# A change to a kernel

A Trainium2 kernel in raw Bass. Each change is traced through the code before it is run; then its result is given, and at the end why.

## The inputs

From the reference program:

~~~python
kernel_name = 'mk_decoder_postln_d1_seqx_r4_3c2bed'
~~~

The reference program's inputs, by name, type and shape:

~~~text
x: float32 [1, 2048, 256]
ctx_1024: float32 [1, 1601, 256]
L0_attn_W_in: float32 [256, 256]
L0_attn_b_in: float32 [256]
L0_attn_log_A: float32 [16, 16]
L0_attn_B_p: float32 [16, 16]
L0_attn_C_p: float32 [16, 16]
L0_attn_W_out: float32 [256, 256]
L0_attn_b_out: float32 [256]
L0_attn_gamma: float32 [256]
L0_attn_beta: float32 [256]
L0_xattn_Wq: float32 [256, 512]
L0_xattn_Wk: float32 [256, 512]
L0_xattn_Wv: float32 [256, 512]
L0_xattn_Wo: float32 [512, 256]
L0_xattn_bo: float32 [256]
L0_ffn_router_w: float32 [16, 256]
L0_ffn_gate_up_proj: float32 [16, 256, 512]
L0_ffn_down_proj: float32 [16, 256, 256]
L0_ffn_shared_gate_w: float32 [1024, 256]
L0_ffn_shared_up_w: float32 [1024, 256]
L0_ffn_shared_down_w: float32 [256, 1024]
~~~

## The kernel

This version passes the check below. Parts that the changes do not touch are left out, as marked.

~~~python
from contextlib import ExitStack
import concourse.bass as bass
from concourse import mybir
F32 = mybir.dt.float32
F32R = mybir.dt.float32r
I32 = mybir.dt.int32
ALU = mybir.AluOpType
ACT = mybir.ActivationFunctionType
AX = mybir.AxisListType
P = 128
S, D = 2048, 256
TILES = S // P
DK = D // P
KEYS = 1601
KEYS_PAD = 1602
KT = (KEYS + P - 1) // P
LAST = KEYS - (KT - 1) * P
HEADS, DH = 8, 64
HID = HEADS * DH
PAIRS = HEADS // 2
QC = 512
CHUNKS = S // QC
QT = QC // P
EPS = 1e-5
TILE_U = 2 * QT
KC = [(0, 402), (402, 400), (802, 400), (1202, 400)]
def before_attention(nc, io, mem):
    K1, K2, V, ident = mem["K1"], mem["K2"], mem["V"], mem["ident"]
    with ExitStack() as ctx:
        def sb(name, shape, dt=F32):
            return ctx.enter_context(nc.sbuf_tensor(name, shape, dt))
        def sem(name):
            return ctx.enter_context(nc.semaphore(name))
        xT = sb("xT", [P, DK, S])
        z = xT[:, :, :].rearrange("p k (a n) -> p (k a) n", n=D)
        state = sb("state", [P, DK, S])
        xring = sb("xring", [P, 2, 4, D])
        w_in = sb("w_in", [P, DK, D])
        w_out = sb("w_out", [P, DK, D])
        ctxT = sb("ctxT", [P, DK, KEYS_PAD])
        wk = sb("wk", [P, DK, HID])
        wv = sb("wv", [P, DK, HID])
        cols = sb("cols", [P, 4, DK])
        rows = mem["x1"]
        decay = sb("decay", [P, 3, DK])
        bB = sb("bB", [P, DK])
        stats = sb("stats", [P, 4, 2, 6])
        mv = sb("mv", [P, 2, TILES, 2])
        ve = sb("ve", [P, 2, TILES])
        rstd = sb("rstd", [P, 2, TILES])
        mhalf = sb("mhalf", [P, 4])
        shift = sb("shift", [P, TILES])
        wq0 = sb("wq0", [P, DK, P])
        x1Tb = w_in[:, :, :].rearrange("p k (a n) -> p a k n", n=P)
        x1T, Q1, mxp, nm = mem["x1T"], mem["Q1"][0], mem["mxp"], mem["nm"]
        banks = [ctx.enter_context(nc.psum_tensor(f"bank_a{i}", [P, 512], F32)) for i in range(8)]
        d_x = [sem(f"d_xT{c}") for c in range(4)]
        d_win, d_rows = sem("d_win"), sem("d_rows")
        d_ident = sem("d_ident")
        d_ctx, d_wv = sem("d_ctx"), sem("d_wv")
        d_xring = [sem(f"d_xring{i}") for i in range(2)]
        d_dup, d_dup0 = sem("d_dup"), sem("d_dup0")
        d_x1 = sem("d_x1")
        d_x1T = [sem(f"d_x1T{i}") for i in range(2)]
        prep = sem("prep")
        a_exp = sem("a_exp")
        p_in, a_u, v_scan = sem("p_in"), sem("a_u"), sem("v_scan")
        p_out, v_z = sem("p_out"), sem("v_z")
        v_link = sem("v_link")
        v_mv1, v_mv2 = sem("v_mv1"), sem("v_mv2")
        g_const, g_link, g_xb, g_rstd1, g_rstd2 = sem("g_const"), sem("g_link"), sem("g_xb"), sem("g_rstd1"), sem("g_rstd2")
        v_b = sem("v_b")
        p_k, a_khi, v_klo = sem("p_k"), sem("a_khi"), sem("v_klo")
        p_v, a_v = sem("p_v"), sem("a_v")
        p_t, a_t = sem("p_t"), sem("a_t")
        g_x1b = sem("g_x1b")
        v_shift2, a_x1 = sem("v_shift2"), sem("a_x1")
        p_q0, a_q0, v_q0 = sem("p_q0"), sem("a_q0"), sem("v_q0")
        p_mx0, v_mx0, v_nm0 = sem("p_mx0"), sem("v_mx0"), sem("v_nm0")
        G = TILES // 4
        kunits = [(p, j) for p in range(PAIRS) for j in range(len(KC))]
        kv = ([("k", n) for n in range(4)] + [("v", n) for n in range(8)] + [("k", n) for n in range(4, 8)]
              + [u for n in range(4) for u in (("k", 8 + 2 * n), ("k", 9 + 2 * n), ("v", 8 + n))]
              + [("v", n) for n in range(12, KT)])
        PIECES = TILE_U * len(KC)
        THREE_FROM = 22
        def slots(out=None, key=None, val=None, norm_b=None, shifts=None, norm_c=None, tr=None, query=None, piece=None,
                  low=None):
            def do(f, n, end):
                if f and 0 <= n < end:
                    f(n)
            pieces = iter(range(PIECES))
            for t in range(len(kv) + 4):
                do(out, t, TILES)
                do(norm_b, t - 5, TILES)
                if t % 4 == 1:
                    do(shifts, (t - 9) // 4, G)
                do(norm_c, t - 10, TILES)
                do(tr, t - 12, TILES)
                if t == 16:
                    do(query, 0, 1)
                if t > 16:
                    do(piece, next(pieces, -1), PIECES)
                if t < len(kv):
                    kind, u = kv[t]
                    do(key if kind == "k" else val, u, 16)
                if t > 16:
                    do(piece, next(pieces, -1), PIECES)
                if t < len(kv) and kv[t][0] == "k":
                    do(low, kv[t][1], 16)
                if t >= THREE_FROM:
                    do(piece, next(pieces, -1), PIECES)
        block = ctx.enter_context(nc.Block())
        @block.sync
        def _(sp):
            sp.dma_start(w_in[:], io["w_inT"].rearrange("(k p) n -> p k n", p=P)).then_inc(d_win, 16)
            sp.dma_start(cols[:], io["cols"]).then_inc(d_win, 16)
            for c in range(4):
                sp.dma_start(xT[:, :, c * 512:(c + 1) * 512],
                             io["xT"].rearrange("(k p) n -> p k n", p=P)[:, :, c * 512:(c + 1) * 512]).then_inc(d_x[c], 16)
            sp.dma_start(w_out[:], io["w_outT"].rearrange("(k p) n -> p k n", p=P)).then_inc(d_rows, 16)
            for i, n in enumerate(("b_out", "gamma", "beta", "bo")):
                sp.dma_start(rows[:, i, :], io[n].partition_broadcast(P)).then_inc(d_rows, 16)
            sp.dma_start(wk[:], io["wk"].rearrange("(k p) n -> p k n", p=P)).then_inc(d_ctx, 16)
            sp.dma_start(ctxT[:], io["ctxT"].rearrange("(k p) n -> p k n", p=P)).then_inc(d_ctx, 16)
            def load_x(g):
                sp.dma_start(xring[:, g % 2], io["x"].rearrange("(t p) n -> p t n", p=P)[:, 4 * g:4 * g + 4, :]
                             ).then_inc(d_xring[g % 2], 16)
            load_x(0)
            sp.dma_start(wv[:], io["wv"].rearrange("(k p) n -> p k n", p=P)).then_inc(d_wv, 16)
            load_x(1)
            sp.dma_start(ident[:], io["ident"]).then_inc(d_ident, 16)
            sp.dma_start(wq0[:], io["wq"].rearrange("(k p) n -> p k n", p=P)[:, :, 0:P]).then_inc(d_ident, 16)
            def repeat_keys(p):
                sp.wait_ge(a_khi, 2 * len(KC) * (p + 1))
                for h in (2 * p, 2 * p + 1):
                    sp.dma_start(K1[DH:P, h, :].bitcast(F32), K1[0:DH, h, :].bitcast(F32)
                                 ).then_inc(d_dup if p else d_dup0, 16)
            def store_x1b(g):
                sp.wait_ge(g_x1b, g + 1)
                sp.dma_start(io["x1b"].rearrange("(t p) n -> p t n", p=P)[:, 4 * g:4 * g + 4, :],
                             z[:, 4 * g:4 * g + 4, :]).then_inc(d_x1, 16)
            repeat_keys(0)
            for g in (2, 3):
                sp.wait_ge(v_b, 4 * (g - 1))
                load_x(g)
            store_x1b(0)
            repeat_keys(1)
            for g in range(1, G):
                store_x1b(g)
            repeat_keys(2)
            repeat_keys(3)
            sp.wait_ge(d_x1, 16 * G)
            sp.wait_ge(d_dup, 16 * (HEADS - 2))
        @block.gpsimd
        def _(pool):
            pool.memset(mhalf[:], -0.5).then_inc(g_const, 1)
            pool.wait_ge(g_const, 1)
            pool.memset(K2[DH:DH + 1, :, :].bitcast(F32), 1.0).then_inc(g_const, 1)
            pool.wait_ge(g_const, 2)
            pool.wait_ge(d_rows, 80)
            links = [0]
            def link(ins):
                links[0] += 1
                ins.then_inc(g_link, 1)
                pool.wait_ge(g_link, links[0])
            def xb(g):
                pool.wait_ge(d_xring[g % 2], 16 * (g // 2 + 1))
                for t in range(4):
                    ins = pool.tensor_tensor(xring[:, g % 2, t], xring[:, g % 2, t], rows[:, 2, :], ALU.add)
                    ins.then_inc(g_xb, 1)
            def inverse(n, g, ready, done):
                pool.wait_ge(ready, 4 * (g + 1))
                link(pool.tensor_scalar(ve[:, n, 4 * g:4 * g + 4], mv[:, n, 4 * g:4 * g + 4, 1], EPS, None, ALU.add))
                pool.tensor_tensor(rstd[:, n, 4 * g:4 * g + 4], ve[:, n, 4 * g:4 * g + 4], mhalf[:], ALU.pow
                                   ).then_inc(done, 1)
            def x1b(g):
                pool.wait_ge(p_t, 4 * (g + 1))
                pool.wait_ge(a_x1, 4 * (g + 1))
                for t in range(4 * g, 4 * g + 4):
                    ins = pool.tensor_tensor(z[:, t, :], z[:, t, :], rows[:, 3, :], ALU.add)
                ins.then_inc(g_x1b, 1)
            def first(g):
                inverse(0, g, v_mv1, g_rstd1)
            def second(g):
                inverse(1, g, v_mv2, g_rstd2)
            for step, g in ((xb, 0), (xb, 1), (first, 0), (first, 1), (second, 0), (xb, 2), (first, 2), (second, 1),
                            (xb, 3), (first, 3), (x1b, 0), (second, 2), (x1b, 1), (second, 3), (x1b, 2), (x1b, 3)):
                step(g)
        @block.scalar
        def _(act):
            act.wait_ge(d_win, 32)
            act.activation(decay[:, 0], cols[:, 1], ACT.Exp).then_inc(a_exp, 1)
            act.wait_ge(prep, 3)
            for n in range(8):
                c, e = n // 2, n % 2
                act.wait_ge(p_in, n + 1)
                act.activation(state[:, e, c * 512:(c + 1) * 512], banks[n % 2][:], ACT.Identity,
                               bias=bB[:, e:e + 1], scale=cols[:, 2, e:e + 1]).then_inc(a_u, 1)
            def key_high(n):
                p, j = kunits[n]
                k0, kn = KC[j]
                act.wait_ge(p_k, n + 1)
                for h in range(2):
                    act.activation(K1[0:DH, 2 * p + h, k0:k0 + kn], banks[4 + n % 2][DH * h:DH * h + DH, 0:kn],
                                   ACT.Copy).then_inc(a_khi, 1)
            def value(n):
                rows_n = P if n < KT - 1 else LAST
                act.wait_ge(p_v, n + 1)
                act.activation(V[0:rows_n, n, :], banks[6 + n % 2][0:rows_n, :], ACT.Copy).then_inc(a_v, 1)
            def transposed(t):
                act.wait_ge(p_t, t + 1)
                if t < QT:
                    act.activation(x1T[:, :, t * P:(t + 1) * P], banks[t % 2][:, 0:D].rearrange("p (k n) -> p k n", k=DK),
                                   ACT.Copy).then_inc(a_t, 1)
                    return
                if t >= QT + 2:
                    act.wait_ge(d_x1T[t % 2], 16 * ((t - QT) // 2))
                act.activation(x1Tb[:, t % 2], banks[t % 2][:, 0:D].rearrange("p (k n) -> p k n", k=DK),
                               ACT.Copy).then_inc(a_t, 1)
                act.wait_ge(a_t, t + 1)
                act.dma_start(io["x1T"].rearrange("(k p) n -> p k n", p=P)[:, :, t * P:(t + 1) * P],
                              x1Tb[:, t % 2]).then_inc(d_x1T[t % 2], 16)
            def norm_c(t):
                if t % 4 == 0:
                    act.wait_ge(v_shift2, t // 4 + 1)
                act.activation(z[:, t], z[:, t], ACT.Identity, bias=shift[:, t:t + 1], scale=rstd[:, 1, t:t + 1]
                               ).then_inc(a_x1, 1)
            def query_high(_):
                act.wait_ge(p_q0, 1)
                for h in range(2):
                    act.activation(Q1[0:DH, h], banks[2][DH * h:DH * h + DH, :], ACT.Copy).then_inc(a_q0, 1)
            slots(key=key_high, val=value, norm_c=norm_c, tr=transposed, query=query_high)
            act.wait_ge(d_x1T[0], 16 * (TILES - QT) // 2)
            act.wait_ge(d_x1T[1], 16 * (TILES - QT) // 2)
        @block.vector
        def _(dve):
            links = [0]
            def link(ins):
                links[0] += 1
                ins.then_inc(v_link, 1)
                dve.wait_ge(v_link, links[0])
            dve.wait_ge(d_win, 32)
            dve.wait_ge(a_exp, 1)
            dve.tensor_tensor(bB[:], cols[:, 0], cols[:, 2], ALU.mult).then_inc(prep, 1)
            dve.tensor_scalar(decay[:, 1], decay[:, 0], 1.0, None, ALU.add).then_inc(prep, 1)
            dve.wait_ge(prep, 2)
            dve.reciprocal(decay[:, 2], decay[:, 1]).then_inc(prep, 1)
            dve.wait_ge(d_rows, 80)
            for k in range(DK):
                dve.tensor_scalar(w_out[:, k], w_out[:, k], cols[:, 3, k:k + 1], None, ALU.mult).then_inc(prep, 1)
            dve.wait_ge(prep, 3)
            for n in range(8):
                c, e = n // 2, n % 2
                dve.wait_ge(a_u, n + 1)
                if c:
                    dve.wait_ge(v_scan, n - 1)
                u = state[:, e, c * 512:(c + 1) * 512]
                dve.tensor_tensor_scan(u, decay[:, 2, e:e + 1].to_broadcast([P, 512]), u,
                                       state[:, e, c * 512 - 1:c * 512] if c else 0.0,
                                       ALU.mult, ALU.add).then_inc(v_scan, 1)
            def key_low(n):
                p, j = kunits[n]
                k0, kn = KC[j]
                dve.wait_ge(a_khi, 2 * (n + 1))
                for h in range(2):
                    dve.tensor_tensor(K2[0:DH, 2 * p + h, k0:k0 + kn], banks[4 + n % 2][DH * h:DH * h + DH, 0:kn],
                                      K1[0:DH, 2 * p + h, k0:k0 + kn].bitcast(F32), ALU.subtract).then_inc(v_klo, 1)
            def norm_a(t):
                if t == 0:
                    dve.wait_ge(d_rows, 80)
                dve.wait_ge(p_out, t + 1)
                dve.tensor_tensor(z[:, t], banks[2 + t % 2][:, 0:D], rows[:, 0, :], ALU.add).then_inc(v_z, 1)
                dve.wait_ge(v_z, t + 1)
                link(dve.bn_stats(stats[:, t % 4, 0, :], z[:, t]))
                dve.bn_aggr(mv[:, 0, t], stats[:, t % 4, 0, :]).then_inc(v_mv1, 1)
            def norm_b(t):
                if t % 4 == 0:
                    dve.wait_ge(g_rstd1, t // 4 + 1)
                dve.wait_ge(g_xb, t + 1)
                link(dve.scalar_tensor_tensor(z[:, t], z[:, t], mv[:, 0, t, 0:1], rows[:, 1, :], ALU.subtract, ALU.mult))
                dve.scalar_tensor_tensor(z[:, t], z[:, t], rstd[:, 0, t:t + 1], xring[:, (t // 4) % 2, t % 4],
                                         ALU.mult, ALU.add).then_inc(v_b, 1)
                dve.wait_ge(v_b, t + 1)
                link(dve.bn_stats(stats[:, t % 4, 1, :], z[:, t]))
                dve.bn_aggr(mv[:, 1, t], stats[:, t % 4, 1, :]).then_inc(v_mv2, 1)
            def shifts(g):
                dve.wait_ge(g_rstd2, g + 1)
                tiles = slice(4 * g, 4 * g + 4)
                dve.scalar_tensor_tensor(shift[:, tiles], mv[:, 1, tiles, 0], -1.0, rstd[:, 1, tiles], ALU.mult, ALU.mult
                                         ).then_inc(v_shift2, 1)
            def query_low(_):
                for h in range(2):
                    dve.wait_ge(a_q0, h + 1)
# ... lines 295 to 306 left out
        def _(pe):
# ... lines 308 to 364 left out
            def piece(n):
# ... lines 366 to 368 left out
                if n == 0:
                    pe.wait_ge(v_q0, 2)
                    pe.wait_ge(d_dup0, 32)
                if n >= 2:
                    pe.wait_ge(v_mx0, n - 1)
# ... lines 374 to 376 left out
STEP_MX = 1 + 2 * QT * len(KC)
CHUNK_MISC = 2 * PAIRS + 2
G_ADDS = KT - 1
DIVS = 8
LAST_V = (3, 5, 7, 9, 11, 12)
SEED = 1
DIVIDE_AFTER = (2, 4, 6, 9, 12, 15, 18, 21)
OUTPUT_AT = (9, 11)
RESIDUAL_AFTER = [3 * (t - 1) for t in OUTPUT_AT]
RING = 4
def attention(nc, io, mem):
    K1, K2, V, ident = mem["K1"], mem["K2"], mem["V"], mem["ident"]
    x1T, mxp, nm = mem["x1T"], mem["mxp"], mem["nm"]
    with ExitStack() as ctx:
        def sb(name, shape, dt=F32):
            return ctx.enter_context(nc.sbuf_tensor(name, shape, dt))
        def sem(name):
            return ctx.enter_context(nc.semaphore(name))
# ... lines 395 to 398 left out
        Q2 = sb("Q2", [P, 2, 2, QC], F32R)
# ... lines 400 to 413 left out
        st = [ctx.enter_context(nc.psum_tensor(f"st{i}", [P, 2 * QC], F32)) for i in range(2)]
        av = ctx.enter_context(nc.psum_tensor("av", [P, QC], F32))
        misc = ctx.enter_context(nc.psum_tensor("misc", [P, QC], F32))
        mx = [ctx.enter_context(nc.psum_tensor(f"mx{i}", [P, QC], F32)) for i in range(2)]
# ... lines 418 to 427 left out
        a_av, p_sum, v_misc, v_o = sem("a_av"), sem("p_sum"), sem("v_misc"), sem("v_o")
        p_wo, v_r, v_mv3, g_rs3, v_x2 = sem("p_wo"), sem("v_r"), sem("v_mv3"), sem("g_rs3"), sem("v_x2")
        v_rsum = sem("v_rsum")
        v_stats = sem("v_stats")
        s_free = sem("s_free")
        v_link3, g_link3, g_ones = sem("v_link3"), sem("g_link3"), sem("g_ones")
        def rows_of(t):
            return P if t < KT - 1 else LAST
        def max_use(c, p):
            return c * CHUNK_MISC + (2 * p + 2 if p else 0)
        def sum_use(c, p):
            return c * CHUNK_MISC + (2 * p + 5 if p < PAIRS - 1 else CHUNK_MISC + 1)
        def out_use(c, a):
            return (c + 1) * CHUNK_MISC + 2 + a
        LAST_SUM_USE = CHUNKS * CHUNK_MISC
        def parity(p):
            return (p + 1) % 2
        block = ctx.enter_context(nc.Block())
        @block.sync
        def _(sp):
            def queries(F, par, n):
                sp.wait_ge(a_hi, (F + 1) * 2)
                sp.sem_inc(s_free, 1)
                if n:
                    sp.wait_ge(p_qk, SEED + (F - 1) * KT)
                sp.sem_inc(s_free, 1)
                sp.dma_start(Q2[0:DH, par].bitcast(F32), Q1[par][0:DH].bitcast(F32)).then_inc(d_q2[par], 16)
            def maxima(F, par):
                sp.wait_ge(v_mT, F + 1)
                sp.sem_inc(s_free, 1)
                for h in range(2):
                    sp.dma_start(Q2[DH:DH + 1, par, h, :].bitcast(F32), mrow[QT * h:QT * h + QT, par, :].bitcast(F32)
                                 ).then_inc(d_m[par], 16)
            def store(c):
                sp.wait_ge(v_x2, (c + 1) * QT)
                sp.sem_inc(s_free, 1)
                sp.dma_start(io["x2"].rearrange("(t p) n -> p t n", p=P)[:, bass.ds(c * QT, QT), :], x1[:]).then_inc(d_x2, 16)
                sp.sem_inc(s_free, 1)
            def chunk(c, first, last):
                for p in range(PAIRS):
                    F = c * PAIRS + (p + 1)
                    maxima(c * PAIRS + p, p % 2)
                    if not (last and p == PAIRS - 1):
                        queries(F, parity(p), True)
                    if p == PAIRS - 2 and not last:
                        sp.wait_ge(p_q, (c + 1) * PAIRS)
                        sp.sem_inc(s_free, 1)
                        sp.sem_inc(s_free, 1)
                        sp.dma_start(x1T[:], io["x1T"].rearrange("(k p) n -> p k n", p=P)[:, :, bass.ds((c + 1) * QC, QC)]
                                     ).then_inc(d_x1Tc, 16)
                    if p == 1 and not first:
                        store(c - 1)
                        sp.wait_ge(d_x2, c * 16)
                        sp.sem_inc(s_free, 1)
                        sp.dma_start(x1[:], io["x1b"].rearrange("(t p) n -> p t n", p=P)[:, bass.ds(c * QT, QT), :]
                                     ).then_inc(d_x1c, 16)
            queries(0, 0, False)
            sp.dma_start(wq[:], io["wq"].rearrange("(k p) n -> p k n", p=P)).then_inc(d_wq, 16)
            sp.dma_start(wo[:], io["wo"].rearrange("(k p) n -> p k n", p=P)).then_inc(d_wo, 16)
            sp.dma_start(x1[:], io["x1b"].rearrange("(t p) n -> p t n", p=P)[:, 0:QT, :]).then_inc(d_x1c, 16)
            chunk(0, True, False)
            with sp.Fori(1, CHUNKS - 1) as c:
                chunk(c, False, False)
            chunk(CHUNKS - 1, False, True)
            sp.wait_ge(p_qk, SEED + (CHUNKS * PAIRS - 1) * KT)
            for c in range(CHUNKS - 1):
                sp.dma_start(mem["x2"][:, c * QT:(c + 1) * QT], io["x2"].rearrange("(t p) n -> p t n", p=P)[:, c * QT:(c + 1) * QT, :]
                             ).then_inc(mem["d_x2i"][c], 16)
            for i, name in enumerate(("s_gateT", "s_upT")):
                sp.dma_start(mem["uncut"][:, i], io[name].rearrange("(k p) n -> p k n", p=P)).then_inc(mem["d_gu"], 16)
        @block.gpsimd
        def _(pool):
            pool.sem_inc(g_add, G_ADDS)
            pool.memset(ones[:], 1.0).then_inc(g_ones, 1)
            pool.wait_ge(g_ones, 1)
            pool.memset(mhalf3[:], -0.5).then_inc(g_ones, 1)
            pool.wait_ge(g_ones, 2)
            pool.memset(eps3[:], EPS).then_inc(g_ones, 1)
            pool.wait_ge(g_ones, 3)
            def inverse(c):
                pool.wait_ge(v_mv3, (c + 1) * QT)
                pool.tensor_tensor(ve3[:], mv3[:, :, 1], eps3[:], ALU.add).then_inc(g_link3, 1)
                pool.wait_ge(g_link3, c + 1)
                pool.tensor_tensor(rstd3[:], ve3[:], mhalf3[:], ALU.pow).then_inc(g_rs3, 1)
                pool.wait_ge(g_rs3, c + 1)
            def chunk(c, first, last):
                for p in range(PAIRS):
                    shared = LAST_V if last and p == PAIRS - 1 else ()
                    for n, t in enumerate(t for t in range(1, KT) if t not in shared):
                        if p == 0 and t == KT - 1 and not first:
                            inverse(c - 1)
                        r = rows_of(t)
                        pool.wait_ge(a_probs, (c * PAIRS + p) * KT + (2 + t + 1))
                        if n == 0:
                            pool.wait_ge(p_sum, SEED + c * PAIRS + p)
                            so_far = probs[:, (p * KT) % RING]
                        else:
                            so_far = accG
                            pool.wait_ge(g_add, (c * PAIRS + p) * G_ADDS + (G_ADDS + n))
                        pool.tensor_tensor(accG[0:r], so_far[0:r], probs[0:r, (p * KT + t) % RING], ALU.add).then_inc(g_add, 1)
            chunk(0, True, False)
            with pool.Fori(1, CHUNKS - 1) as c:
                chunk(c, False, False)
            chunk(CHUNKS - 1, False, True)
        @block.scalar
        def _(act):
            act.sem_inc(a_probs, 2)
            act.sem_inc(a_av, SEED)
            def q_high(F, par, h, n):
                act.wait_ge(p_q, F + 1)
                if n and h == 0:
                    act.wait_ge(p_qk, SEED + (F - 1) * KT)
                act.activation(Q1[par][0:DH, h], mx[par][DH * h:DH * h + DH, :], ACT.Copy).then_inc(a_hi, 1)
            def exp(c, p, t):
                g = p * KT + t
                s, r = g % RING, rows_of(t)
                last_step = isinstance(c, int) and c * PAIRS + p == CHUNKS * PAIRS - 1
                act.wait_ge(p_qk, SEED + c * PAIRS * KT + (g + 1))
                act.wait_ge(p_pv, c * PAIRS * KT + (g + 1))
                old = (t - RING) % KT
# ... lines 548 to 561 left out
            def chunk(c, first, last):
                for p in range(PAIRS):
                    ahead = not (last and p == PAIRS - 1)
                    F = c * PAIRS + (p + 1)
                    if ahead:
                        q_high(F, parity(p), 0, True)
                        q_high(F, parity(p), 1, True)
                    if p > 0:
                        copy_av(c, p - 1)
                    elif not first:
                        copy_av(c - 1, PAIRS - 1)
                    for t in range(KT):
                        exp(c, p, t)
# ... lines 575 to 581 left out
        def _(dve):
# ... lines 583 to 639 left out
            def chunk(c, first, last):
                for p in range(PAIRS):
                    ahead = not (last and p == PAIRS - 1)
                    F = c * PAIRS + (p + 1)
# ... lines 644 to 685 left out
        def _(pe):
# ... lines 687 to 691 left out
            def q_proj(pair, par):
                for k in range(DK):
                    mm = pe.matmul(mx[par][:], wq[:, k, pair * P:(pair + 1) * P], x1T[:, k, :],
                                   start=(k == 0), stop=(k == DK - 1))
                mm.then_inc(p_q, 1)
# ... lines 697 to 730 left out
                for h in range(2):
                    mm = pe.matmul(av[h * DH:(h + 1) * DH, :], V[0:r, t, (2 * p + h) * DH:(2 * p + h + 1) * DH],
                                   probs[0:r, g % RING, h * QC:(h + 1) * QC], start=(t == 0), stop=(t == KT - 1))
                mm.then_inc(p_pv, 1)
            def sums(c, p, use, shared=False):
                S0 = c * PAIRS + p
                parts = [accG]
                if shared:
                    parts.append(accL)
                    pe.wait_ge(v_add, len(LAST_V))
                    pe.wait_ge(g_add, CHUNKS * PAIRS * G_ADDS + G_ADDS - len(LAST_V))
                else:
                    pe.wait_ge(g_add, (S0 + 2) * G_ADDS)
                pe.wait_ge(v_misc, SEED + use)
                for acc in parts:
                    for h in range(2):
                        mm = pe.matmul(misc[h * DH:(h + 1) * DH, :], ones[:], acc[:, h * QC:(h + 1) * QC],
                                       start=acc is parts[0], stop=acc is parts[-1])
                mm.then_inc(p_sum, 1)
            def output(c, a):
                pe.wait_ge(d_wo, 16)
                pe.wait_ge(v_misc, SEED + out_use(c, a))
                pe.wait_ge(v_o, SEED + (c * PAIRS + PAIRS) * DIVS)
                for i in (2 * a, 2 * a + 1):
                    for p in range(PAIRS):
                        mm = pe.matmul(misc[:, (i % 2) * D:(i % 2 + 1) * D], oT[:, p, i * P:(i + 1) * P], wo[:, p, :],
                                       start=(p == 0), stop=(p == PAIRS - 1))
                    mm.then_inc(p_wo, 1)
            def last_output(end):
                steps = CHUNKS * PAIRS
                if not end:
                    pe.wait_ge(v_o, SEED + (steps - 1) * DIVS)
                    pe.wait_ge(v_mx, steps * STEP_MX)
                for i in range(QT):
                    if end:
                        pe.wait_ge(v_o, SEED + (steps - 1) * DIVS + (i + 1) * DIVS // QT)
                    for p in ((PAIRS - 1,) if end else range(PAIRS - 1)):
                        mm = pe.matmul(mx[i // 2][:, (i % 2) * D:(i % 2 + 1) * D], oT[:, p, i * P:(i + 1) * P], wo[:, p, :],
                                       start=(p == 0 and i % 2 == 0), stop=end, skip_group_check=True)
                    if end:
                        mm.then_inc(p_wo, 1)
            def chunk(c, first, last):
                for p in range(PAIRS):
                    ahead = not (last and p == PAIRS - 1)
                    F, pair, par = c * PAIRS + (p + 1), (p + 1) % PAIRS, parity(p)
                    before = (c, p - 1) if p else None if first else (c - 1, PAIRS - 1)
                    use = F * STEP_MX
                    done = [0]
                    def next_piece():
                        done[0] += 1
                        if ahead and done[0] < STEP_MX:
                            max_scores(F, pair, par, use, done[0])
                    scores_1(c, p, 0)
                    max_transpose(c, p)
                    scores_1(c, p, 1)
                    if ahead:
                        pe.wait_ge(v_mx, use - 1)
                        if first and p == 0:
                            pe.wait_ge(d_wq, 16)
                        if pair == 0:
                            pe.wait_ge(d_x1Tc, (c + 1) * 16)
                        q_proj(pair, par)
                    if before:
                        values(*before, KT - 1)
                    scores_2(c, p, 0)
                    scores_2(c, p, 1)
                    if before:
                        sums(*before, sum_use(*before))
                    values(c, p, 0)
                    for t in range(2, KT):
                        scores_1(c, p, t)
                        next_piece()
                        scores_2(c, p, t)
                        next_piece()
                        values(c, p, t - 1)
                        next_piece()
                        if p == 0 and not first and t in OUTPUT_AT:
                            output(c - 1, OUTPUT_AT.index(t))
            pe.wait_ge(g_ones, 1)
            chunk(0, True, False)
            with pe.Fori(1, CHUNKS - 1) as c:
                chunk(c, False, False)
            chunk(CHUNKS - 1, False, True)
            values(CHUNKS - 1, PAIRS - 1, KT - 1)
            last_output(False)
            sums(CHUNKS - 1, PAIRS - 1, LAST_SUM_USE, shared=True)
            last_output(True)
EXPERTS, FE = 16, 256
SF = 1024
FK = SF // P
ETILES = TILES + EXPERTS - 1
GRID_REV, GRID_THR, GRID_J, GRID_ID = 0, EXPERTS, EXPERTS + TILES, EXPERTS + TILES + ETILES
GRID = GRID_ID + TILES
ROW = D + 1
ZT = 4
def route_and_share(nc, io, mem):
    x2, pos, te, ident = mem["x2"], mem["pos"], mem["te"], mem["ident"]
    w_gate_up, w_down = mem["w_gate_up"], mem["w_down"]
    with ExitStack() as ctx:
        def sb(name, shape, dt=F32):
            return ctx.enter_context(nc.sbuf_tensor(name, shape, dt))
        def sem(name):
            return ctx.enter_context(nc.semaphore(name))
        wgu = [[sb(f"w{n}_{part}", [P, DK, SF], F32R) for part in ("high", "low")] for n in ("gate", "up")]
        uncut = [mem["uncut"][:, i] for i in range(2)]
        x2s = sb("x2s", [P, TILES // 2, ROW])
        x2T = [sb("x2T", [P, DK, S], F32R), mem["x2T_low"]]
        wr = sb("wr", [P, DK, EXPERTS])
        wr_parts = [sb(f"wr_{part}", [P, DK, EXPERTS], F32R) for part in ("high", "low")]
        wd = sb("wd", [P, FK, D])
        upper = sb("upper", [P, P])
        allone = sb("allone", [P, P])
        grid = sb("grid", [P, GRID])
        zero = sb("zero", [P, ROW])
        hT = sb("hT", [P, FK, 512])
        lg = sb("lg", [P, TILES, EXPERTS])
        top = sb("top", [P, TILES])
        esc = sb("esc", [P, 3, TILES])
        work = sb("work", [P, 2, TILES, EXPERTS])
# ... lines 850 to 863 left out
        bt = [ctx.enter_context(nc.psum_tensor(f"bt{i}", [P, 512], F32)) for i in range(2)]
        bg = [ctx.enter_context(nc.psum_tensor(f"bg{i}", [P, 512], F32)) for i in range(2)]
        bu = [ctx.enter_context(nc.psum_tensor(f"bu{i}", [P, 512], F32)) for i in range(2)]
        br = ctx.enter_context(nc.psum_tensor("br", [P, 512], F32))
        bp = ctx.enter_context(nc.psum_tensor("bp", [P, 512], F32))
# ... lines 869 to 880 left out
        LOGITS_AT = {0: 0, 2: 1, 4: 2, 6: 3}
        lgT = work[0:EXPERTS, :, :, :].rearrange("p a t n -> p (a t n)")
        def bank_of(t):
            return (bt[0], bt[1], br, bp)[t] if t < QT else bt[t % 2]
# ... lines 885 to 888 left out
        def _(sp):
            sp.dma_start(wr[:], io["routerT"].rearrange("(k p) n -> p k n", p=P)).then_inc(d_r, 16)
            sp.dma_start(grid[:], io["grid"]).then_inc(d_r, 16)
            sp.dma_start(upper[:], io["upper"]).then_inc(d_r, 16)
            sp.dma_start(wd[:], io["s_downT"].rearrange("(k p) n -> p k n", p=P)).then_inc(d_wd, 16)
            sp.wait_ge(g_zero, 1)
            for t in range(0, ETILES, ZT):
                n = min(ZT, ETILES - t)
                sp.dma_start(io["sorted_x"].rearrange("(t p) n -> p t n", p=P)[:, t:t + n, :],
                             zero[:].unsqueeze(1).to_broadcast([P, n, ROW])
                             ).then_inc(d_zero, 16)
            def load_gate_up(e):
                sp.dma_start(w_gate_up[:, e * DK:(e + 4) * DK, :],
                             io["gate_up"].rearrange("e (k p) n -> p (e k) n", p=P)[:, e * DK:(e + 4) * DK, :]
                             ).then_inc(mem["d_experts"], 16)
            for e in range(4, EXPERTS, 4):
                load_gate_up(e)
            down_rows = io["down"].rearrange("e (k p) n -> p (e k) n", p=P)
            sp.dma_start(w_down[:, 0:EXPERTS, :], down_rows[:, 0:EXPERTS, :]).then_inc(mem["d_experts"], 16)
            sp.wait_ge(v_wlo, 2 * FK)
            load_gate_up(0)
            sp.wait_ge(d_zero, 16 * ((ETILES + ZT - 1) // ZT))
            sp.wait_ge(d_scatter, 16 * TILES)
            sp.wait_ge(p_gu, CHUNKS * FK)
            for r in range(UNROLL):
                sp.dma_start(mem["xs"][:, r], io["sorted_x"].rearrange("(t p) n -> p t n", p=P)[:, r, :]
                             ).then_inc(mem["d_xs"][r], 16)
            sp.dma_start(w_down[:, EXPERTS:2 * EXPERTS, :], down_rows[:, EXPERTS:2 * EXPERTS, :]
                         ).then_inc(mem["d_experts"], 16)
        @block.gpsimd
        def _(pool):
            pool.memset(constl[:, 0], EPS).then_inc(g_vel, 1)
            pool.wait_ge(g_vel, 1)
            pool.memset(constl[:, 1], -0.5).then_inc(g_vel, 1)
            pool.wait_ge(g_vel, 2)
            pool.wait_ge(v_mvl, 2 * QT)
            pool.tensor_tensor(rsl[:, 0], mvl[:, :, 1], constl[:, 0], ALU.add).then_inc(g_vel, 1)
            pool.wait_ge(g_vel, 3)
            pool.tensor_tensor(rsl[:, 1], rsl[:, 0], constl[:, 1], ALU.pow).then_inc(g_rsl, 1)
            pool.memset(zero[:], 0.0).then_inc(g_zero, 1)
            pool.wait_ge(g_zero, 1)
            pool.memset(allone[:], 1.0).then_inc(g_zero, 1)
            pool.wait_ge(g_zero, 2)
            pool.memset(onesr[:], 1.0).then_inc(g_zero, 1)
            pool.wait_ge(g_zero, 3)
            pool.memset(carry[:, 0, :], 0.0).then_inc(g_zero, 1)
            pool.wait_ge(g_zero, 4)
            pool.wait_ge(v_score, 2)
            pool.wait_ge(v_last, QT)
            for half in range(2):
                tiles = range(half * TILES // 2, (half + 1) * TILES // 2)
                if half:
                    pool.wait_ge(d_scatter, 16 * TILES // 2)
                else:
                    pool.wait_ge(d_r, 48)
                for n, t in enumerate(tiles):
                    pool.tensor_scalar(x2s[:, n, 0:D], x2[:, t], esc[:, 2, t:t + 1], 0.0, ALU.mult, ALU.add
                                       ).then_inc(g_x2s, 1)
                pool.tensor_copy(x2s[:, :, D], grid[:, GRID_ID + tiles[0]:GRID_ID + tiles[-1] + 1]).then_inc(g_zero, 1)
                if not half:
                    pool.wait_ge(v_pos, 1)
                    pool.wait_ge(d_zero, 16 * ((ETILES + ZT - 1) // ZT))
                pool.wait_ge(g_zero, 4 + half + 1)
                for n, t in enumerate(tiles):
                    pool.wait_ge(g_x2s, t + 1)
                    pool.indirect_dma_start(io["sorted_x"][:, :], bass.IndirectOffsetOnAxis(pos[:, t:t + 1], 0),
                                            x2s[:, n, :], None).then_inc(d_scatter, 16)
        @block.scalar
        def _(act):
            def cut_high(f):
                act.wait_ge(d_gu, 32)
                for n in range(2):
                    act.activation(wgu[n][0][:, :, f * P:(f + 1) * P], uncut[n][:, :, f * P:(f + 1) * P], ACT.Copy
                                   ).then_inc(a_whi, 1)
            def copy_transposed(tiles):
                for t in tiles:
                    act.wait_ge(p_tr, t + 1)
                    act.activation(x2T[0][:, :, t * P:(t + 1) * P], bank_of(t)[:, 0:D].rearrange("p (k n) -> p k n", k=DK),
                                   ACT.Copy).then_inc(a_tr, 1)
            def gates(c):
                for f in range(FK):
                    if isinstance(c, int):
                        copy_transposed(tiles_at(f)[:1])
                    act.wait_ge(p_gu, c * FK + (f + 1))
                    act.activation(hT[:, f], bg[f % 2][:], ACT.Silu).then_inc(a_silu, 1)
                    if isinstance(c, int) and f + 2 < FK:
                        cut_high(f + 2)
                    if isinstance(c, int):
                        copy_transposed(tiles_at(f)[1:])
                    if isinstance(c, int) and f in LOGITS_AT:
                        act.wait_ge(p_lgT, 2 * LOGITS_AT[f] + 1)
                        act.activation(lgT, br[0:EXPERTS, :], ACT.Copy).then_inc(a_lgT, 1)
            cut_high(0)
            copy_transposed(range(QT))
            cut_high(1)
            act.wait_ge(d_r, 48)
            act.activation(wr_parts[0][:], wr[:], ACT.Copy).then_inc(a_wr, 1)
            gates(0)
            act.wait_ge(v_route, 2)
            act.activation(esc[:, 0], top[:], ACT.Exp, scale=-1.0).then_inc(a_sc, 1)
            with act.Fori(1, CHUNKS) as c:
                gates(c)
# ... lines 991 to 1173 left out
UNROLL = 6
TURNS = (ETILES - 1) // UNROLL
def experts(nc, io, mem):
    base, pos, te, ident = mem["x2"], mem["pos"], mem["te"], mem["ident"]
    w_gate_up, w_down = mem["w_gate_up"], mem["w_down"]
    with ExitStack() as ctx:
        def sb(name, shape, dt=F32):
            return ctx.enter_context(nc.sbuf_tensor(name, shape, dt))
        def sem(name):
            return ctx.enter_context(nc.semaphore(name))
# ... lines 1184 to 1199 left out
        bx = [ctx.enter_context(nc.psum_tensor(f"bx{i}", [P, 512], F32)) for i in range(2)]
        bgu = [ctx.enter_context(nc.psum_tensor(f"bgu{i}", [P, 512], F32)) for i in range(2)]
        bh = [ctx.enter_context(nc.psum_tensor(f"bh{i}", [P, 512], F32)) for i in range(2)]
        by = [ctx.enter_context(nc.psum_tensor(f"by{i}", [P, 512], F32)) for i in range(2)]
# ... lines 1204 to 1215 left out
        def _(sp):
            xs_rows = io["sorted_x"].rearrange("(t p) n -> p t n", p=P)
            def load(j, r):
                sp.dma_start(xs[:, r], xs_rows[:, bass.ds(j, 1), :].squeeze(1)).then_inc(d_xs[r], 16)
            with sp.Fori(0, TURNS - 1) as i:
                for r in range(UNROLL):
                    sp.wait_ge(p_x, i * UNROLL + (r + 1))
                    sp.wait_ge(v_row, i * UNROLL + (r + 1))
                    sp.sem_inc(s_turn, 1)
                    load(i * UNROLL + (r + UNROLL), r)
            for j in range(TURNS * UNROLL, ETILES):
                sp.wait_ge(p_x, j - UNROLL + 1)
                sp.wait_ge(v_row, j - UNROLL + 1)
                load(j, j % UNROLL)
            for r in range(UNROLL):
                sp.wait_ge(d_y[r], 16 * ((ETILES - 1 - r) // UNROLL + 1))
            for g in range(TILES // 4):
                sp.dma_start(yg[:, 4 * g:4 * g + 4, :],
                             io["routed"][1:S + 1, :].rearrange("(t p) n -> p t n", p=P)[:, 4 * g:4 * g + 4, :]
                             ).then_inc(d_yg[g], 16)
            out_rows = io["out"].rearrange("(t p) n -> p t n", p=P)
            for t in range(0, TILES, 2):
                sp.wait_ge(a_out, t + 2)
                sp.dma_start(out_rows[:, t:t + 2, :], base[:, t:t + 2, :]).then_inc(d_out, 16)
            sp.wait_ge(d_out, 16 * TILES // 2)
        @block.gpsimd
        def _(pool):
            pool.memset(mhalf4[:], -0.5).then_inc(g_c4, 1)
            pool.wait_ge(g_c4, 1)
            pool.memset(eps4[:], EPS).then_inc(g_c4, 1)
            pool.wait_ge(g_c4, 2)
            def store(j, r, turn):
                pool.wait_ge(v_y, j + 1)
                pool.sem_inc(g_c4, 1)
                if r or turn is not None:
                    before = (r - 1) % UNROLL
                    pool.wait_ge(d_y[before], 16 * ((0 if turn is None else turn) + (1 if r else 0)))
                    pool.sem_inc(g_c4, 1)
                pool.indirect_dma_start(io["routed"][:, :], bass.IndirectOffsetOnAxis(row[:, r:r + 1], 0),
                                        ysb[:, r, :], None).then_inc(d_y[r], 16)
            for r in range(UNROLL):
                store(r, r, None)
            with pool.Fori(1, TURNS) as i:
                for r in range(UNROLL):
                    store(i * UNROLL + r, r, i)
            for j in range(TURNS * UNROLL, ETILES):
                store(j, j % UNROLL, j // UNROLL)
            def inverse(g):
                pool.wait_ge(v_mv4, 4 * (g + 1))
                pool.tensor_tensor(ve4[:, 4 * g:4 * g + 4], mv4[:, 4 * g:4 * g + 4, 1], eps4[:], ALU.add).then_inc(g_l4, 1)
                pool.wait_ge(g_l4, g + 1)
                pool.tensor_tensor(rstd4[:, 4 * g:4 * g + 4], ve4[:, 4 * g:4 * g + 4], mhalf4[:], ALU.pow).then_inc(g_r4, 1)
            for g in range(4):
                inverse(g)
        @block.scalar
        def _(act):
            def copy_x(j, r):
                act.wait_ge(p_x, j + 1)
                act.activation(xsT[:, r], bx[r % 2][:, 0:D], ACT.Copy).then_inc(a_x, 1)
            def gate(j, r):
                act.wait_ge(p_e, j + 1)
                act.activation(sil[:, r], bgu[r % 2][:, 0:FE], ACT.Silu).then_inc(a_s, 1)
            copy_x(0, 0)
            copy_x(1, 1)
            gate(0, 0)
            with act.Fori(0, TURNS - 1) as i:
                for n in range(UNROLL):
                    copy_x(i * UNROLL + (n + 2), (2 + n) % UNROLL)
                    gate(i * UNROLL + (n + 1), (1 + n) % UNROLL)
            for j in range((TURNS - 1) * UNROLL + 1, ETILES):
                if j + 1 < ETILES:
                    copy_x(j + 1, (j + 1) % UNROLL)
                gate(j, j % UNROLL)
            for t in range(TILES):
                if t % 4 == 0:
                    act.wait_ge(v_shift, t // 4 + 1)
                act.activation(base[:, t], base[:, t], ACT.Identity, bias=shift4[:, t:t + 1], scale=rstd4[:, t:t + 1]
                               ).then_inc(a_out, 1)
# ... lines 1294 to 1340 left out
        def _(pe):
            def expert_of(j):
                return pe.value_load(te[0:1, bass.ds(j, 1)], min_val=0, max_val=EXPERTS - 1)
            def transpose_x(j, r, landed):
                pe.wait_ge(d_xs[r], landed)
                if not (isinstance(j, int) and j < 2):
                    pe.wait_ge(a_x, j - 1)
                for k in range(DK):
                    mm = pe.transpose(bx[r % 2][:, k * P:(k + 1) * P], xs[:, r, k * P:(k + 1) * P], ident[:])
                mm.then_inc(p_x, 1)
            def gate_up(j, r, e):
                pe.wait_ge(a_x, j + 1)
                for k in range(DK):
                    mm = pe.matmul(bgu[r % 2][:], xsT[:, r, k * P:(k + 1) * P],
                                   w_gate_up[:, bass.ds(e * DK + k, 1), :].squeeze(1), start=(k == 0), stop=(k == DK - 1))
                mm.then_inc(p_e, 1)
            def transpose_h(j, r):
                pe.wait_ge(v_hh, j + 1)
                if not (isinstance(j, int) and j < 2):
                    pe.wait_ge(v_hT, j - 1)
                for k in range(DK):
                    mm = pe.transpose(bh[r % 2][:, k * P:(k + 1) * P], h[:, r, k * P:(k + 1) * P], ident[:])
                mm.then_inc(p_h, 1)
            def down(j, r):
                e = expert_of(j)
                pe.wait_ge(v_hT, j + 1)
                if not (isinstance(j, int) and j < 2):
                    pe.wait_ge(v_y, j - 1)
                for k in range(DK):
                    mm = pe.matmul(by[r % 2][:, 0:D], hTt[:, r, k * P:(k + 1) * P],
                                   w_down[:, bass.ds(e * DK + k, 1), :].squeeze(1), start=(k == 0), stop=(k == DK - 1))
                mm.then_inc(p_y, 1)
            def slot(j, n, i):
                r0, r1, r2 = n, (n + 1) % UNROLL, (n + 2) % UNROLL
                e = expert_of(j)
                if not (isinstance(j, int) and j == ETILES - 1):
                    transpose_x(j + 1, r2, (i + 1 + (n + 2) // UNROLL) * 16)
                transpose_h(j - 1, r0)
                gate_up(j, r1, e)
                down(j - 1, r0)
            transpose_x(0, 0, 16)
            transpose_x(1, 1, 16)
            pe.wait_ge(mem["d_experts"], 16 * (EXPERTS // 4 + 2))
            gate_up(0, 0, expert_of(0))
            for n in range(UNROLL):
                slot(1 + n, n, 0)
            with pe.Fori(1, TURNS - 1) as i:
                for n in range(UNROLL):
                    slot(i * UNROLL + (1 + n), n, i)
            for j in range((TURNS - 1) * UNROLL + 1, ETILES):
                slot(j, (j - 1) % UNROLL, (j - 1) // UNROLL)
            transpose_h(ETILES - 1, (ETILES - 1) % UNROLL)
            down(ETILES - 1, (ETILES - 1) % UNROLL)
def program(nc, io, stages=3):
    with ExitStack() as outer:
        def sb(name, shape, dt=F32):
            return outer.enter_context(nc.sbuf_tensor(name, shape, dt))
        def next_address():
            return (nc.sbuf_base + 31) // 32 * 32
        mem = {"ident": sb("ident", [P, P]),
               "x1": sb("x1", [P, QT, D])}
        start = next_address()
        mem["x2"] = nc.alloc_sbuf_tensor_at("x2", [P, TILES, D], F32, offset=start)
        mem["uncut"] = nc.alloc_sbuf_tensor_at("uncut", [P, 2, DK, SF], F32, offset=start + 4 * TILES * D)
        mem["d_x2i"] = [outer.enter_context(nc.semaphore(f"d_x2i{c}")) for c in range(CHUNKS - 1)]
        mem["d_gu"] = outer.enter_context(nc.semaphore("d_gu"))
        mem["d_xs"] = [outer.enter_context(nc.semaphore(f"d_xs{i}")) for i in range(UNROLL)]
        mem["d_experts"] = outer.enter_context(nc.semaphore("d_experts"))
        with ExitStack() as ctx:
            for name, shape, dt in (("K1", [P, HEADS, KEYS_PAD], F32R), ("K2", [P, HEADS, KEYS_PAD], F32R),
                                    ("V", [P, KT, HID], F32),
                                    ("x1T", [P, DK, QC], F32),
                                    ("mxp", [P, 2, TILE_U, len(KC)], F32),
                                    ("nm", [P, 2, TILE_U], F32)):
                mem[name] = ctx.enter_context(nc.sbuf_tensor(name, shape, dt))
            mem["Q1"] = [ctx.enter_context(nc.sbuf_tensor("Q1a", [P, 2, QC], F32R))]
            before_attention(nc, io, mem)
            if stages > 1:
                attention(nc, io, mem)
        if stages > 2:
            sb("x2_place", [P, TILES, D])
            mem["w_gate_up"] = sb("w_gate_up", [P, EXPERTS * DK, 2 * FE])
            w_down_at = next_address()
            mem["w_down"] = sb("w_down", [P, EXPERTS * DK, D])
            mem["pos"] = sb("pos", [P, TILES], mybir.dt.uint32)
            mem["te"] = sb("te", [P, ETILES], I32)
            mem["x2T_low"] = nc.alloc_sbuf_tensor_at("x2T_low", [P, DK, S], F32R, offset=w_down_at + 4 * EXPERTS * D)
            mem["xs"] = nc.alloc_sbuf_tensor_at("xs", [P, UNROLL, ROW], F32, offset=next_address())
            route_and_share(nc, io, mem)
            experts(nc, io, mem)
_SCRATCH = {"x1b": (S, D), "x1T": (D, S), "x2": (S, D), "sorted_x": (ETILES * P, ROW), "routed": (S + 1, D)}
def kernel(x, ctx_1024, L0_attn_W_in, L0_attn_b_in, L0_attn_log_A, L0_attn_B_p, L0_attn_C_p, L0_attn_W_out,
           L0_attn_b_out, L0_attn_gamma, L0_attn_beta, L0_xattn_Wq, L0_xattn_Wk, L0_xattn_Wv, L0_xattn_Wo,
           L0_xattn_bo, L0_ffn_router_w, L0_ffn_gate_up_proj, L0_ffn_down_proj, L0_ffn_shared_gate_w,
           L0_ffn_shared_up_w, L0_ffn_shared_down_w):
    import numpy as np
    import concourse.bacc as bacc
    from concourse.bass_utils import run_bass_kernel_spmd
    ctx_rows = ctx_1024[0]
    host = {
        "x": x[0], "xT": x[0].T, "ctxT": np.concatenate([ctx_rows, ctx_rows[-1:]]).T,
        "w_inT": L0_attn_W_in.T, "w_outT": L0_attn_W_out.T,
        "cols": np.stack([np.reshape(a, (DK, P)) for a in (L0_attn_b_in, L0_attn_log_A, L0_attn_B_p, L0_attn_C_p)]
                         ).transpose(2, 0, 1),
        "b_out": L0_attn_b_out, "gamma": L0_attn_gamma, "beta": L0_attn_beta, "bo": L0_xattn_bo,
        "wq": L0_xattn_Wq, "wk": L0_xattn_Wk, "wv": L0_xattn_Wv, "wo": L0_xattn_Wo,
        "routerT": L0_ffn_router_w.T, "gate_up": L0_ffn_gate_up_proj, "down": L0_ffn_down_proj,
        "s_gateT": L0_ffn_shared_gate_w.T, "s_upT": L0_ffn_shared_up_w.T, "s_downT": L0_ffn_shared_down_w.T,
        "ident": np.eye(P, dtype=np.float32), "upper": np.triu(np.ones((P, P), np.float32), 1),
        "grid": np.concatenate([np.tile(np.concatenate([EXPERTS - np.arange(EXPERTS), P * np.arange(TILES), np.arange(ETILES)]
                                       ).astype(np.float32), (P, 1)),
                                (1 + np.arange(P)[:, None] + P * np.arange(TILES)[None, :]).astype(np.float32)], 1),
    }
    nc = bacc.Bacc("TRN2", target_bir_lowering=False, num_devices=1)
    io, arrays = {}, {}
    for name, a in host.items():
        a = np.ascontiguousarray(a)
        arrays["in_" + name] = a
        io[name] = nc.dram_tensor("in_" + name, a.shape, mybir.dt.from_np(a.dtype), kind="ExternalInput").ap()
    for name, shape in _SCRATCH.items():
        io[name] = nc.dram_tensor("scratch_" + name, shape, F32, kind="Internal").ap()
    io["out"] = nc.dram_tensor("out_0", (S, D), F32, kind="ExternalOutput").ap()
    program(nc, io)
    r = run_bass_kernel_spmd(nc, [arrays], core_ids=[0])
    return r.results[0]["out_0"].reshape(1, S, D)
~~~

## The check

Each version is built for the chip and then run in the instruction-level simulator with its race detector on. The run must end, and the outputs must be finite and agree with the reference within bounds. A version can fail by a data race, a semaphore race, a deadlock, NaN or inf, wrong values, a read of memory that it has not written, or a refusal by the build. The simulator fills memory that was never written with NaN and refuses most reads of bytes that still belong to an earlier tile. The race detector takes semaphore waits and drains, with what follows from them, as order. Queue order serves between TensorE's matmuls and transposes, except in the row-tile case below; on another engine it does not order a compute instruction's write after an earlier compute instruction's read, whatever the distance. It also counts as data races, when nothing orders them, two engines on one PSUM bank and 32-partition quadrant, reads included; two matmuls from different row tiles of one tiling mode into one bank and quadrant; and two Pool instructions in which different Q7 cores both read or both write the same 16 partitions, the cores being counted from each operand's start partition. A wait on an engine's compute instruction covers its earlier compute instructions. Most reads of SBUF or PSUM bytes last written under another tensor's name are refused, padding included.

## Change 1, to the kernel above

~~~diff
--- before.py
+++ after.py
@@ -59,7 +59,8 @@
         d_ident = sem("d_ident")
         d_ctx, d_wv = sem("d_ctx"), sem("d_wv")
         d_xring = [sem(f"d_xring{i}") for i in range(2)]
-        d_dup, d_dup0 = sem("d_dup"), sem("d_dup0")
+        d_dup0 = sem("d_dup0")
+        d_dup = mem["d_dup"]
         d_x1 = sem("d_x1")
         d_x1T = [sem(f"d_x1T{i}") for i in range(2)]
         prep = sem("prep")
@@ -146,12 +147,12 @@
                 load_x(g)
             store_x1b(0)
             repeat_keys(1)
-            for g in range(1, G):
-                store_x1b(g)
+            store_x1b(1)
             repeat_keys(2)
+            store_x1b(2)
+            store_x1b(3)
             repeat_keys(3)
             sp.wait_ge(d_x1, 16 * G)
-            sp.wait_ge(d_dup, 16 * (HEADS - 2))
         @block.gpsimd
         def _(pool):
             pool.memset(mhalf[:], -0.5).then_inc(g_const, 1)
@@ -787,6 +788,7 @@
                         pe.wait_ge(v_mx, use - 1)
                         if first and p == 0:
                             pe.wait_ge(d_wq, 16)
+                            pe.wait_ge(mem["d_dup"], (HEADS - 2) * 16)
                         if pair == 0:
                             pe.wait_ge(d_x1Tc, (c + 1) * 16)
                         q_proj(pair, par)
@@ -1402,6 +1404,7 @@
         start = next_address()
         mem["x2"] = nc.alloc_sbuf_tensor_at("x2", [P, TILES, D], F32, offset=start)
         mem["uncut"] = nc.alloc_sbuf_tensor_at("uncut", [P, 2, DK, SF], F32, offset=start + 4 * TILES * D)
+        mem["d_dup"] = outer.enter_context(nc.semaphore("d_dup"))
         mem["d_x2i"] = [outer.enter_context(nc.semaphore(f"d_x2i{c}")) for c in range(CHUNKS - 1)]
         mem["d_gu"] = outer.enter_context(nc.semaphore("d_gu"))
         mem["d_xs"] = [outer.enter_context(nc.semaphore(f"d_xs{i}")) for i in range(UNROLL)]
~~~

### Trace

1. The diff, hunk by hunk.
- Hunk 1: `d_dup` is no longer a local semaphore of `before_attention`; it is taken from `mem["d_dup"]`. `d_dup0` stays local.
- Hunk 2: SP's order becomes store 1, `repeat_keys(2)`, store 2, store 3, `repeat_keys(3)`. The final `sp.wait_ge(d_dup, 16 * (HEADS - 2))` is removed. Buffers: K1 rows 64 to 127 of heads 2 to 7, `z`, DRAM `x1b`.
- Hunk 3: PE in `attention` gains `pe.wait_ge(mem["d_dup"], (HEADS - 2) * 16)` under `first and p == 0`.
- Hunk 4: `program` allocates `d_dup` from the `outer` stack.

2. Name and lifetime. `mem["d_dup"]` is set before `before_attention(nc, io, mem)` runs, so the lookup finds it. As an `outer` semaphore it survives the exit of `before_attention`, so no semaphore of `attention` can be given its number while copies are in flight. `d_gu` and `d_x2i` have the same scope. One more live semaphore in the later stages is a small growth.

3. Count. `repeat_keys(p)` issues two DMAs, heads 2p and 2p+1. p=0 goes to `d_dup0`: 2 x 16 = 32, which PE's `pe.wait_ge(d_dup0, 32)` takes. p=1, 2, 3 go to `d_dup`: 6 x 16 = 96. The new wait is (8-2) x 16 = 96, the full total. The Trainium skill warns, on DMA semaphores, that an intermediate value does not say which transfer landed when several share one semaphore. Here only the whole sum is awaited, so no partial mix of increments can meet it.

4. Does the SP reorder close a cycle? `repeat_keys(2)` waits `a_khi` >= 2*4*3 = 24, so ACT's `key_high(11)`; `repeat_keys(3)` waits 32, `key_high(15)`. Stores 2 and 3 now stand between them, waiting `g_x1b` >= 3 and 4. Pool raises `g_x1b` after `p_t`, `a_x1` and its own steps; those hang on PE, ACT, DVE and on `load_x(2)`, `load_x(3)`, which SP has issued earlier. In the printed lines nothing waits on `d_x1` except SP itself, and `d_dup` is awaited only in the next stage. Parts of PE's `before_attention` code are left out, but the printed piece waits on `d_dup0`, issued first. No cycle follows.

5. What did the removed wait protect? First, `z`: `sp.wait_ge(d_x1, 16 * G)` stays and still counts 64, so the four reads of `z` and writes of `x1b` finish before the stage ends. Second, K1. Each copy reads `K1[0:DH, h]` and writes `K1[DH:P, h]`. K1 is allocated in `program`'s `ctx`, which covers both stages, so no bytes change name while the copies fly.

6. Who touches K1 rows 64 to 127 in `attention` before the wait? In `chunk(0, True, False)`, p=0, PE runs `scores_1(0, 0, 0)`, `max_transpose(0, 0)`, `scores_1(0, 0, 1)`, then the wait. The bodies are left out; the arguments name pair 0, heads 0 and 1, whose copies PE waited for through `d_dup0`. The first pair-1 work is `max_scores(1, 1, 0, ...)`, called only from `next_piece()`, inside the `t` loop that begins at 2, after the wait. `done` starts at 0, so no pair-1 call comes earlier. For p=1, 2, 3 and the later chunks, PE is already past the wait; a single wait for 96 covers heads 2 to 7.

7. Is the wait reached once and always? `ahead` is true at first chunk, p=0 (`last` is False). The `Fori` body has `first` False, so no loop repeats it. PE cannot stick: SP passed its `a_khi` waits within the earlier stage and issued all six DMAs there, and their data needs no attention work.

8. Later writers over K1. `mem["x2"]` and `mem["uncut"]` lie over K1's start. SP loads them after `sp.wait_ge(p_qk, SEED + (CHUNKS * PAIRS - 1) * KT)`, increments that PE makes long after its wait for 96. So the copies' reads and writes are ordered before those loads through PE. DVE's `key_low` only reads `K1[0:DH]`, as the copies do, so reads meet reads.

9. Weighing. No fault was found. The riskiest access is PE's first pair-1 reading of K1's upper half in `max_scores`; `pe.wait_ge(mem["d_dup"], (HEADS - 2) * 16)` closes it, standing ahead of every `next_piece()`. A residual doubt is whether a left-out body touches heads other than its arguments name. The forecast is that the version passes.

Verdict before the run: it passes the check (chance of passing: 93 in 100).

### Result

The version passed the check.

## Why change 1 passed

A near version failed with a data race:

~~~text
RaceCondition: Single-core race (core 0)
WRITE(Q2) without proper synchronization with prior op READ(xT) that updates d_x1 to 64, but this WRITE only waited on d_x1 >= 0. Both are SDMA packets (numbered per (queue, engine) ring, over the whole run, in the order their producers registered them): prior is packets on HWDGE queue of SP (qSPDynamicHW) engines 0,1,2,3,4,5,6,7,8,9,10,11,12,13,14,15 (#29 on engine 0); current is packets on HWDGE queue of SP (qSPDynamicHW) engines 0,1,2,3,4,5,6,7,8,9,10,11,12,13,14,15 (#32 on engine 0): the two DMAs spray these bytes over their engines differently (or the simulator does not know which engine  [cut]
[cut]
~~~

From that version to this one:

~~~diff
--- before.py
+++ after.py
@@ -61,5 +61,7 @@
         d_xring = [sem(f"d_xring{i}") for i in range(2)]
         d_dup0 = sem("d_dup0")
-        d_dup, d_x1, d_x1T = mem["d_dup"], mem["d_x1"], mem["d_x1T"]
+        d_dup = mem["d_dup"]
+        d_x1 = sem("d_x1")
+        d_x1T = [sem(f"d_x1T{i}") for i in range(2)]
         prep = sem("prep")
         a_exp = sem("a_exp")
@@ -151,4 +153,5 @@
             store_x1b(3)
             repeat_keys(3)
+            sp.wait_ge(d_x1, 16 * G)
         @block.gpsimd
         def _(pool):
@@ -230,4 +233,6 @@
                     act.activation(Q1[0:DH, h], banks[2][DH * h:DH * h + DH, :], ACT.Copy).then_inc(a_q0, 1)
             slots(key=key_high, val=value, norm_c=norm_c, tr=transposed, query=query_high)
+            act.wait_ge(d_x1T[0], 16 * (TILES - QT) // 2)
+            act.wait_ge(d_x1T[1], 16 * (TILES - QT) // 2)
         @block.vector
         def _(dve):
@@ -481,8 +486,5 @@
             sp.dma_start(wq[:], io["wq"].rearrange("(k p) n -> p k n", p=P)).then_inc(d_wq, 16)
             sp.dma_start(wo[:], io["wo"].rearrange("(k p) n -> p k n", p=P)).then_inc(d_wo, 16)
-            sp.wait_ge(mem["d_x1"], TILES // QT * 16)
             sp.dma_start(x1[:], io["x1b"].rearrange("(t p) n -> p t n", p=P)[:, 0:QT, :]).then_inc(d_x1c, 16)
-            for i in range(2):
-                sp.wait_ge(mem["d_x1T"][i], (TILES - QT) // 2 * 16)
             chunk(0, True, False)
             with sp.Fori(1, CHUNKS - 1) as c:
@@ -1404,6 +1406,4 @@
         mem["uncut"] = nc.alloc_sbuf_tensor_at("uncut", [P, 2, DK, SF], F32, offset=start + 4 * TILES * D)
         mem["d_dup"] = outer.enter_context(nc.semaphore("d_dup"))
-        mem["d_x1"] = outer.enter_context(nc.semaphore("d_x1"))
-        mem["d_x1T"] = [outer.enter_context(nc.semaphore(f"d_x1T{i}")) for i in range(2)]
         mem["d_x2i"] = [outer.enter_context(nc.semaphore(f"d_x2i{c}")) for c in range(CHUNKS - 1)]
         mem["d_gu"] = outer.enter_context(nc.semaphore("d_gu"))
~~~

The place where it could most easily have broken is the end of `before_attention`, where scratch tensors are released. `z` is a view of `xT`, a tensor of that stage, and `store_x1b` reads it by DMA. After the stage, `attention` allocates `Q2`, and the near version's message shows that it falls on `xT` bytes.

The near version dropped `sp.wait_ge(d_x1, 16 * G)` at the end of the first stage. It waited for the same 64 only before the `x1` load, after `queries(0, 0, False)` had issued the write of `Q2`. The message names that pair: WRITE(`Q2`) against READ(`xT`), with `d_x1` waited for only to 0. Both DMAs were on the SP queue. That did not order them: the message gives as its reason that the two spray these bytes over their engines differently, or that the simulator does not know which engine. This agrees with the Trainium skill, on DMA: nothing orders DMAs across the engines, and only the full completion count shows that a DMA has finished.

The version here keeps the 64 before the stage ends, so the four stores have finished reading first. The wait on `d_dup` could move because its copies read and write only K1, which `program` allocates across both stages. The first reads of the upper half for heads 2 to 7 come through `max_scores`, behind PE's wait for 96. Bodies left out, `max_scores` among them, rest on the pass. The rule comes from the message, with support from the skill.

On a chip. No chip run of this version is shown, and a pass in the simulator leaves that open.

The trace in hindsight. The forecast was right. Step 5 decided it: `d_x1` is still awaited to 64 for `z`, and K1 lives in `program`'s `ctx`. Step 6 has two false phrases. "The first pair-1 work is `max_scores(1, 1, 0, ...)`" is wrong in its order: `q_proj(pair, par)` with pair 1 is issued before it, though also after the new wait and without touching K1. The third argument is wrong too: `parity(0)` is (0 + 1) % 2 = 1, so the call has 1, not 0. Step 6 also rested on left-out bodies of `scores_1`, `max_transpose` and `max_scores`; the pass settles its doubt about the heads they touch for the simulator.

To carry over. When a DMA's completion wait is moved past the end of a stage, check whether every tensor the DMA reads or writes outlives that stage. If not, and nothing else orders the DMA before the first write to the reused bytes, the wait must precede that write; issue on the same queue does not by itself order the two, since their bytes may run on different DMA engines.
